# A change to a kernel

A Trainium2 kernel in raw Bass. Each change is traced through the code before it is run; then its result is given, and at the end why.

## The inputs

From the reference program:

~~~python
kernel_name = 'mk_seq_postln_d2_jaxref_r8_804cb2'
~~~

The reference program's inputs, by name, type and shape:

~~~text
L0_attn_x: float32 [2, 1024, 256]
L0_attn_w_qkv: float32 [256, 768]
L0_attn_w_out: float32 [256, 256]
L0_attn_b_out: float32 [256]
L0_ffn_W_up: float32 [1024, 256]
L0_ffn_W_gate: float32 [1024, 256]
L0_ffn_W_down: float32 [256, 1024]
L1_attn_Wq: float32 [256, 256]
L1_attn_Wkv: float32 [256, 128]
L1_attn_Wo: float32 [256, 256]
L1_attn_bo: float32 [256]
L1_ffn_w_gate: float32 [1024, 256]
L1_ffn_w_up: float32 [1024, 256]
L1_ffn_w_down: float32 [256, 1024]
~~~

## The kernel

This version passes the check below. Parts that the changes do not touch are left out, as marked.

~~~python
from contextlib import ExitStack
import numpy as np
import concourse.bass as bass
from concourse import mybir
ALU = mybir.AluOpType
ACT = mybir.ActivationFunctionType
AX = mybir.AxisListType
F32 = mybir.dt.float32
F32R = mybir.dt.float32r
BF16 = mybir.dt.bfloat16
P = 128
B, T, D = 2, 1024, 256
TOK = B * T
NT = TOK // P
TB = T // P
KD = D // P
H, HD = 16, 16
HG = 4
NG = H // HG
N = B * NG
E = 1024
KE = E // P
CH = 512
NC = TOK // CH
RING = 4
CT = CH // P
WIN, GLOB = 32, 64
PARTS = 3
Q_PART = (0, 0, 0, 1, 1, 2)
K_PART = (0, 1, 2, 0, 1, 0)
NPAIR = len(Q_PART)
BUFS = 3
NPOS = 9
# ... lines 34 to 39 left out
class Layer:
    def __init__(self, index):
        self.index = index
        self.first_row = 0 if index == 0 else NPOS
        self.score_rows = self.first_row + NPAIR * HD
        self.rows = self.score_rows + 2
        self.key_sets = HG if index == 0 else 3
        self.kv_width = D if index == 0 else D // HG
# ... lines 48 to 51 left out
def score_steps(qt):
    i0 = qt * P
    turn = max(GLOB, i0 + WIN)
    steps = [("left", a, b, 0) for a, b in cut(GLOB, turn)]
# ... lines 56 to 58 left out
    return sorted(steps, key=lambda s: s[1] // CH)
# ... lines 60 to 70 left out
def plan(layer, late, scores, values, ends):
    units = list(range(HG * TB)) if scores else []
# ... lines 73 to 76 left out
    steps, given = [], 0
# ... lines 78 to 100 left out
    return steps
def with_preparation(steps, nq):
    at = {2: [("gather", 0), ("turn_attn", 0), ("copy_attn", 0), ("gather", 1)],
          4: [("project", 0), ("add", 0), ("turn_attn", 1), ("copy_attn", 1)],
          6: [("project", 1), ("add", 1), ("normalise", 0)],
          8: [("turn_x", 0), ("high", 0), ("low", 0), ("normalise", 1)],
          10: [("turn_x", 1), ("high", 1), ("low", 1)]}
    out = []
    for step in steps:
        out.append(step)
# ... lines 111 to 117 stand in the diff
    x_loaded = [sem(f"x_loaded{c}") for c in range(NC)] if i == 0 else None
    ident_loaded = sem("ident_loaded") if i == 0 else None
    const_loaded = sem("const_loaded") if i == 0 else None
# ... lines 121 to 124 left out
    xt_dve = sem("xt_dve" + tag)
    proj_full = sem("proj_full" + tag)
    part1 = sem("part1_done" + tag)
# ... lines 128 to 134 stand in the diff
    cw_step = sem("cw_step" + tag)
    xc_ready = sem("xc_ready" + tag)
    ones_set = sem("ones_set" + tag)
    abs_sum = sem("abs_sum" + tag)
    total = sem("abs_total" + tag)
# ... lines 140 to 154 stand in the diff
            xct = sb(st, "xct", [P, KD, TOK], F32)
            xc = sb(st, "xc", [P, CT, D], F32)
            vt = sb(st, "vt", [P, B, T + GLOB], F32)
            cw = sb(st, "cw", [P, 4, NT], F32)
            units = [(b, m, c) for b in range(B) for m in (KD, 0, 1) for c in range(2)]
            v_units = list(range(B))
        turns = [(c, s, k) for c in range(NC) for s in range(1 + i) for k in range(KD)]
        def is_q(m):
            return m < KD
        def rows_of(m):
            return P if i == 0 or is_q(m) else L.kv_width
# ... lines 166 to 171 stand in the diff
            order = [("qk", u) for u in range(len(units))]
            order[4:4] = [("v", 0)]
            order += [("v", 1)]
# ... lines 175 to 186 stand in the diff
                cols = slice(c * CH, (c + 1) * CH)
                if i == 0 or is_q(m):
# ... lines 189 to 201 stand in the diff
                nc.gpsimd.memset(K.ones[:], 1.0).then_inc(ones_set, 1)
                nc.gpsimd.memset(K.power[:], -0.5).then_inc(ones_set, 1)
                pool.wait_ge(x_loaded[NC - 1], 16)
                for j, wt in enumerate(dram.ffn[0]):
                    wt = wt.rearrange("(k p) n -> p k n", p=P)
                    pool.dma_start(wf[:, j, :].rearrange("p (k n) -> p k n", k=wt.shape[1]), wt
                                   ).then_inc(ffn_loaded[j], 16)
                pool.dma_start(K.identb[:], dram.identb).then_inc(const_loaded, 16)
                pool.dma_start(K.tri[:], dram.tri).then_inc(const_loaded, 16)
                pool.dma_start(K.band[:], dram.band).then_inc(const_loaded, 16)
                for j in range(2):
                    pool.dma_start(K.bias[:, j, :], dram.bias[j].to_broadcast((P, D))).then_inc(const_loaded, 16)
                pool.wait_ge(const_loaded, 16 * 5)
        @block.scalar
        def _(act):
            if i == 0:
                act.dma_start(w[:], dram.wq[0].rearrange("(k p) n -> p k n", p=P)).then_inc(w_loaded, 16)
            else:
                act.dma_start(w[:, :, 0:D], dram.wq[1].rearrange("(k p) n -> p k n", p=P)).then_inc(w_loaded, 16)
                act.dma_start(w[:, :, D:NW], dram.wkv.rearrange("(k p) n -> p k n", p=P)).then_inc(w_loaded, 16)
                act.wait_ge(cw_step, 1)
                nc.scalar.activation(cw[:, 1, :], cw[:, 0, :], ACT.Exp, scale=-1.0).then_inc(cw_step, 1)
            for n, (c, s, k) in enumerate(turns):
                if k == 0:
                    act.wait_ge(xt_full, n + 1)
                    dst = xct if s else xt
                    nc.scalar.copy(dst[:, k, c * CH:(c + 1) * CH], ps[:, n % 2, :]).then_inc(xt_act, 1)
# ... lines 229 to 235 stand in the diff
                    if i == 0:
                        b, c = v_units[u]
                        for j in range(2):
                            nc.scalar.copy(K.v_all[:, b * NG:(b + 1) * NG, 2 * c + j, :],
                                           ps[:, 6 + u % 2, j * D:(j + 1) * D].rearrange("p (g d) -> p g d", g=NG)
                                           ).then_inc(v_done, 1)
                    else:
                        nc.scalar.copy(K.v_all[:, u * NG:(u + 1) * NG, :, :],
                                       ps[:, 6 + u, :].rearrange("p (t g d) -> p g t d", t=TB, g=NG)
                                       ).then_inc(v_done, 1)
                    continue
                b, m, c = units[u]
                r = rows_of(m)
# ... lines 249 to 255 stand in the diff
                    if c == 0:
                        nc.scalar.copy(vt[r:P, b, T:T + GLOB], ps[r:P, 2 + u % 4, 0:GLOB]).then_inc(vt_done, 1)
                if u >= 1:
                    second_part(u - 1)
            second_part(len(units) - 1)
        @block.vector
        def _(dve):
# ... lines 263 to 270 left out
            def scaled(c):
                if c >= 1:
                    dve.wait_ge(xt_full, turns.index((c - 1, 1, 1)) + 1)
                for t in range(CT):
                    nc.vector.tensor_scalar(xc[:, t, :], x[:, CT * c + t, :], cw[:, 3, CT * c + t:CT * c + t + 1],
                                            None, ALU.mult).then_inc(xc_ready, 1)
            for n, (c, s, k) in enumerate(turns):
                if i == 1 and s == 0 and k == 0:
                    scaled(c)
                if k == 1:
                    dve.wait_ge(xt_full, n + 1)
                    dst = xct if s else xt
                    nc.vector.tensor_copy(dst[:, k, c * CH:(c + 1) * CH], ps[:, n % 2, :]).then_inc(xt_dve, 1)
# ... lines 284 to 290 stand in the diff
                    j = piece
                    dve.wait_ge(ffn_loaded[j], 16)
                    nc.vector.tensor_reduce(wsum[:, j:j + 1], wf[:, j, :], AX.X, ALU.add,
                                            apply_absolute_value=True).then_inc(abs_sum, 1)
                elif piece == 3:
                    dve.wait_ge(total, 1)
                    nc.vector.tensor_scalar(K.scales[:], ps[:, 0, 0:3], 1.0 / (D * E), QUANT_EPS, ALU.mult,
                                            ALU.add).then_inc(tern, 1)
                    dve.wait_ge(tern, 1)
                    for s in range(2):
                        nc.vector.tensor_scalar(thr[:, s, :], K.scales[:], 0.5 - s, None, ALU.mult).then_inc(tern, 1)
# ... lines 302 to 311 stand in the diff
                        ternary(u - 1)
                    continue
                b, m, c = units[u]
                r = rows_of(m)
                dve.wait_ge(part1, u + 1)
                if u >= RING:
# ... lines 318 to 324 stand in the diff
        @block.tensor
        def _(pe):
# ... lines 327 to 342 left out
            for what, u in order:
# ... lines 344 to 367 left out
                b, m, c = units[u]
                if u >= 4:
                    pe.wait_ge(rest1, u - 3)
                    copies = sum((2 if cc == 0 else 1) for (_, mm, cc) in units[:u - 3] if mm == KD) if i else 0
                    if copies:
                        pe.wait_ge(vt_done, copies)
                src = xct if i == 1 and is_q(m) else xt
                t0 = b * T + c * CH
                for k in range(KD):
# ... lines 377 to 382 stand in the diff
    ps, attn, ident, identb, tri, band = K.ps, K.attn, K.ident, K.identb, K.tri, K.band
    R0, RS, RA = L.first_row, L.score_rows, L.rows
# ... lines 385 to 397 stand in the diff
    max_done = sem("max_done" + tag)
    m_high = sem("m_high" + tag)
# ... lines 400 to 408 left out
    evicted = sem("evicted" + tag)
    o_turned = sem("o_turned" + tag)
# ... lines 411 to 418 stand in the diff
        prob = sb(st, "prob" + tag, [P, 2, HG, CH], F32)
        wf = K.staging
        negm = sb(st, "negm" + tag, [P, NU], F32)
        mpart = sb(st, "mpart" + tag, [P, 2, P // 2], BF16)
        mrow = sb(st, "mrow" + tag, [P, P], BF16)
        ot = sb(st, "ot" + tag, [P, CH], F32)
        rec = sb(st, "rec" + tag, [P, 2, CT * HG], F32)
        first = plan(L, False, True, False, False)
        start = plan(L, False, True, True, False)
        steady = plan(L, True, True, True, False)
        final = with_preparation(plan(L, True, False, True, True), NQ)
        def all_groups(eng, step):
            step(0, 0, start)
            with eng.Fori(0, (N - 2) // BUFS) as turn_:
                for r in range(BUFS):
                    step(turn_ * BUFS + (r + 1), (r + 1) % BUFS, steady)
            step(N - 1, (N - 1) % BUFS, final)
# ... lines 436 to 451 stand in the diff
                sp.wait_ge(m_copied, n + 1)
                if i == 1 and n + 1 < N:
                    load_turn(n + 1)
# ... lines 455 to 484 stand in the diff
            def stage(n):
                buf = n % BUFS
                if i == 0:
                    nc.gpsimd.tensor_copy(vst[:, buf, :, :, 0:HD],
                                          K.v_all[:, n, :, :].rearrange("p t (h d) -> p t h d", h=HG)
                                          ).then_inc(v_staged, 1)
                else:
                    nc.gpsimd.tensor_copy(vst[:, buf, 0:TB, 0, 0:HD], K.v_all[:, n, :, :]).then_inc(v_staged, 1)
                    nc.gpsimd.tensor_copy(vst[0:GLOB, buf, TB, 0, 0:HD], K.v_all[0:GLOB, n, TB - 1, :]
# ... lines 494 to 499 left out
            for n in range(N - BUFS):
                if i == 1 and n < 3:
# ... lines 502 to 504 left out
                    pool.dma_start(wf[:].rearrange("p (k n) -> p k n", k=wt.shape[1]), wt).then_inc(w_loaded, 16)
                    pool.wait_ge(w_loaded, 16 * (n + 1))
                    nc.gpsimd.tensor_copy(K.wffn[:, n, 0, :], wf[:]).then_inc(w_cut, 1)
                    pool.wait_ge(w_cut, 2 * n + 1)
                    nc.gpsimd.tensor_tensor(K.wffn[:, n, 1, :], wf[:], K.wffn[:, n, 0, :].bitcast(F32),
                                            ALU.subtract).then_inc(w_cut, 1)
# ... lines 511 to 514 left out
        def score_banks(u):
            return ps[:, S_BANK + 2 * (u % 2):S_BANK + 2 * (u % 2) + 2, :].rearrange("p a c -> p (a c)")
        @block.vector
        def _(dve):
            def step(group, buf, steps):
                for what, k, later in steps:
                    n = group + later
                    if what == "max":
                        lo, hi = maximum_columns(L, k % TB)
                        dve.wait_ge(s_full, n * NU + (k + 1))
                        nc.vector.tensor_reduce(negm[:, k:k + 1], score_banks(k)[:, lo:hi], AX.X, ALU.max,
                                                negate=True).then_inc(max_done, 1)
                    elif what == "rows":
                        dve.wait_ge(max_done, n * NU + NU)
                        nc.vector.tensor_copy(mpart[:, 0, 0:NU], negm[:]).then_inc(m_high, 1)
                        dve.wait_ge(m_high, n + 1)
                        nc.vector.tensor_tensor(mpart[:, 1, 0:NU], negm[:], mpart[:, 0, 0:NU],
                                                ALU.subtract).then_inc(m_cut, 1)
                        dve.wait_ge(m_turned, n + 1)
                        if steps is not first:
                            dve.wait_ge(m_sent, n * 32)
                        nc.vector.tensor_copy(mrow[:], ps[:, SIDE, :].bitcast(BF16)[:, 0:P]).then_inc(m_copied, 1)
                    elif what == "norm":
# ... lines 538 to 540 left out
                        side = ps[:, SIDE, :].rearrange("p (a d) -> p a d", d=2 * HD)
                        nc.vector.reciprocal(rec[:, k, :], side[:, :, HD]).then_inc(o_rec, 1)
# ... lines 543 to 554 left out
        def _(act):
            def step(group, buf, steps):
                for what, k, later in steps:
                    n = group + later
                    if what == "exp":
                        half, kt = quads[k // HG]
                        lo, hi = columns_of(L, half, kt)
                        rows = key_tile(L, kt)[1]
                        q = k // HG
                        if k % HG == 0 and (q >= 2 or steps is not start):
                            act.wait_ge(values_done, n * NQ + (q - 1))
                        act.wait_ge(t_full, n * NX + (k + 1))
                        nc.scalar.activation(prob[0:rows, q % 2, k % HG, lo % CH:lo % CH + hi - lo],
                                             ps[0:rows, T_BANK + k % 2, lo % CH:lo % CH + hi - lo],
                                             ACT.Exp).then_inc(exp_done, 1)
                    elif what == "evict":
                        act.wait_ge(values_done, n * NQ + (last_quad[k] + 1))
                        if k == 1:
                            act.wait_ge(o_turned, n * 2 + 1)
# ... lines 574 to 580 stand in the diff
            def score(u, par):
                h, qt = u // TB, u % TB
                i0 = qt * P
                S = score_banks(u)
                q = qop[0:RS, par, h, i0:i0 + P]
                def mm(a, b, lhs, rhs, start):
                    return nc.tensor.matmul(S[:, a:b], lhs, rhs, start=start, stop=True, skip_group_check=True)
                if i == 0:
                    for a, b in cut(0, i0 + P):
                        mm(a, b, q, kop[0:RS, par, h, a:b], True)
# ... lines 591 to 602 left out
            def shifted(k, par):
# ... lines 604 to 606 left out
                j0, rows = key_tile(L, kt)
# ... lines 608 to 625 left out
            def values(qd, par):
# ... lines 627 to 636 left out
                for h in range(HG):
                    last = nc.tensor.matmul(ps[32 * h:32 * h + 32, O_BANK, lo % CH:lo % CH + hi - lo],
                                            vst[:, par, vt_, h % v_heads, :],
                                            prob[:, qd % 2, h, lo % CH:lo % CH + hi - lo],
                                            start=opening and not uniform, stop=True, skip_group_check=True)
                return last
            def step(group, buf, steps):
                for what, k, later in steps:
                    n = group + later
# ... lines 646 to 652 stand in the diff
                            pe.wait_ge(max_done, n * NU + (k - 1))
# ... lines 654 to 659 stand in the diff
                                            mpart[:].rearrange("p k u -> p (k u)"), identb[:]).then_inc(m_turned, 1)
                    elif what == "exp":
# ... lines 662 to 664 left out
                        if k >= 2 or steps is not start:
                            pe.wait_ge(exp_done, n * NX + (k - 1))
                        shifted(k, b).then_inc(t_full, 1)
                    elif what == "values":
# ... lines 669 to 673 left out
                        pe.wait_ge(exp_done, n * NX + HG * (k + 1))
                        values(k, b).then_inc(values_done, 1)
                    elif what == "norm":
                        pe.wait_ge(evicted, n * 2 + (k + 1))
                        if k == 1 and not (steps is final and later == 0):
                            pe.wait_ge(m_copied, n + 2)
                        elif k == 1 or steps is not start:
# ... lines 681 to 683 left out
                        for j in range(CT):
                            last = nc.tensor.transpose(ps[:, SIDE, j * P:(j + 1) * P], ot[:, j * P:(j + 1) * P],
                                                       ident[:])
# ... lines 687 to 694 stand in the diff
            for b in range(BUFS):
                used[b] = 1
            step(-1, -1, first)
            step(0, 0, start)
            with pe.Fori(0, (N - 2) // BUFS) as turn_:
                for r in range(BUFS):
                    used[(r + 2) % BUFS] = turn_ + (1 + (r + 2) // BUFS)
                    step(turn_ * BUFS + (r + 1), (r + 1) % BUFS, steady)
            step(N - 1, (N - 1) % BUFS, final)
class Preparation:
    STEPS = ("gather", "turn_attn", "copy_attn", "project", "add", "inverse", "normalise", "turn_x", "high", "low")
    def __init__(self, nc, sem, sb, stack, K, L):
        tag = str(L.index)
        self.nc, self.K = nc, K
        self.wo_loaded = sem("wo_loaded" + tag)
        self.residual = sem("residual" + tag)
        self.normed = sem("normed" + tag)
        self.gathered = sem("gathered" + tag)
        self.a_full = sem("a_full" + tag)
        self.a_done = sem("a_done" + tag)
        self.y_full = sem("y_full" + tag)
        self.n_full = sem("n_full" + tag)
        self.n_hi = sem("n_hi" + tag)
        self.n_lo = sem("n_lo" + tag)
        self.gate_full = sem("gate_full" + tag)
        self.added = [sem(f"added{tag}{s}") for s in range(2)]
        self.stat = [sem(f"stat{tag}{s}") for s in range(2)]
        self.mean_done = [sem(f"mean_done{tag}{s}") for s in range(2)]
        self.eps_done = [sem(f"eps_done{tag}{s}") for s in range(2)]
        self.rstd = [sem(f"rstd{tag}{s}") for s in range(2)]
        self.normal = [sem(f"normal{tag}{s}") for s in range(2)]
        self.stats = sb(stack, "stats" + tag, [P, 2, NT, 6], F32)
        self.mv = sb(stack, "mv" + tag, [P, 2, NT, 2], F32)
        self.inv = sb(stack, "inv" + tag, [P, 2, 2, NT], F32)
        self.wo = sb(stack, "wo" + tag, [P, KD, D], F32)
        self.ag = K.staging[:, 0:CT * D].rearrange("p (t d) -> p t d", t=CT)
        self.at = K.staging[:, CT * D:].rearrange("p (k c) -> p k c", k=KD)
        self.xs = sb(stack, "xs" + tag, [P, 2, 2, KD, CH], F32R)
    def bank(self, c, k):
        return self.K.ps[:, (0, 2, 6, 6)[c] + k, :]
    def dve(self, dve, what, c):
        nc, K = self.nc, self.K
        if what == "gather":
# ... lines 738 to 740 left out
            if c >= 1:
                dve.wait_ge(self.a_full, KD * c)
# ... lines 743 to 745 left out
        elif what == "copy_attn":
            if c >= 1:
                dve.wait_ge(self.y_full, 2 * c)
            for k in range(KD):
                dve.wait_ge(self.a_full, KD * c + k + 1)
                nc.vector.tensor_copy(self.at[:, k, :], self.bank(c, k)).then_inc(self.a_done, 1)
        elif what == "add":
            dve.wait_ge(self.residual, NT)
            for half in range(2):
                t0 = CT * c + 2 * half
                dst = K.x[:, t0:t0 + 2, :].rearrange("p t d -> p (t d)")
                dve.wait_ge(self.y_full, 2 * c + half + 1)
                nc.vector.tensor_tensor(dst, self.bank(c, half), dst, ALU.add).then_inc(self.added[0], 1)
            self.measure(dve, c, 0)
        elif what == "normalise":
            self.normalise(dve, c, 0)
        elif what == "low":
            for k in range(KD):
                dve.wait_ge(self.n_hi, c * KD + k + 1)
                nc.vector.tensor_tensor(self.xs[:, c % 2, 1, k, :], self.bank(c, k),
                                        self.xs[:, c % 2, 0, k, :].bitcast(F32), ALU.subtract).then_inc(self.n_lo, 1)
    def measure(self, dve, c, second):
        nc, x = self.nc, self.K.x
        for t in range(CT * c, CT * c + CT):
            dve.wait_ge(self.added[second], t // 2 + 1)
            nc.vector.bn_stats(self.stats[:, second, t, :], x[:, t, :]).then_inc(self.stat[second], 1)
        for t in range(CT * c, CT * c + CT):
            dve.wait_ge(self.stat[second], t + 1)
            nc.vector.bn_aggr(self.mv[:, second, t, :], self.stats[:, second, t, :]).then_inc(self.mean_done[second], 1)
    def normalise(self, dve, c, second):
        nc, x = self.nc, self.K.x
        dve.wait_ge(self.rstd[second], c + 1)
        for t in range(CT * c, CT * c + CT):
            nc.vector.tensor_scalar(x[:, t, :], x[:, t, :], self.mv[:, second, t, 0:1],
                                    self.inv[:, second, 1, t:t + 1], ALU.subtract, ALU.mult
                                    ).then_inc(self.normal[second], 1)
    def inverse(self, pool, c, second):
        nc = self.nc
        tiles = slice(CT * c, CT * c + CT)
        pool.wait_ge(self.mean_done[second], CT * (c + 1))
        nc.gpsimd.tensor_scalar(self.inv[:, second, 0, tiles], self.mv[:, second, tiles, 1], LN_EPS, 0.0, ALU.add,
                                ALU.add).then_inc(self.eps_done[second], 1)
        pool.wait_ge(self.eps_done[second], c + 1)
        nc.gpsimd.tensor_tensor(self.inv[:, second, 1, tiles], self.inv[:, second, 0, tiles], self.K.power[:],
                                ALU.pow).then_inc(self.rstd[second], 1)
    def act(self, act, what, c):
        nc = self.nc
        if what == "high":
            if c >= 2:
                act.wait_ge(self.gate_full, KE * (c - 1))
            for k in range(KD):
                act.wait_ge(self.n_full, c * KD + k + 1)
                nc.scalar.copy(self.xs[:, c % 2, 0, k, :], self.bank(c, k)).then_inc(self.n_hi, 1)
    def pe(self, pe, what, c):
        nc, K = self.nc, self.K
        if what == "turn_attn":
            pe.wait_ge(self.gathered, c + 1)
            if c == 3:
                pe.wait_ge(self.n_lo, KD * c)
# ... lines 805 to 809 left out
        elif what == "project":
            if c == 0:
                pe.wait_ge(self.wo_loaded, 16)
            pe.wait_ge(self.a_done, KD * (c + 1))
# ... lines 814 to 827 left out
def feed_forward(nc, sem, sb, K, L, dram, prep):
    i = L.index
    tag = str(i)
    ps, x = K.ps, K.x
# ... lines 832 to 845 left out
    with ExitStack() as st:
# ... lines 847 to 855 left out
        if last_layer:
            @block.sync
            def _(sp):
                for c in range(NC):
                    sp.wait_ge(prep.normal[1], CT * (c + 1))
                    sp.dma_start(out_dst[:, CT * c:CT * c + CT, :], x[:, CT * c:CT * c + CT, :]).then_inc(stored, 16)
                sp.wait_ge(stored, 16 * NC)
        @block.gpsimd
        def _(pool):
            for u in range(NC * KE):
                c, e = u // KE, u % KE
                pool.wait_ge(h_hi, u + 1)
                nc.gpsimd.tensor_tensor(hs[:, e, 1, :], hf[:, u % 2, :], hs[:, e, 0, :].bitcast(F32),
                                        ALU.subtract).then_inc(h_lo, 1)
# ... lines 870 to 876 left out
        def _(act):
            def round_hidden(u):
# ... lines 879 to 882 left out
                nc.scalar.copy(hs[:, e, 0, :], hf[:, u % 2, :]).then_inc(h_hi, 1)
            for u in range(NC * KE):
# ... lines 885 to 891 left out
                for what, k in between.get(u, ()):
                    prep.act(act, what, k)
            round_hidden(NC * KE - 1)
        @block.vector
        def _(dve):
            def add_second(c):
                for half in range(2):
                    t0 = CT * c + 2 * half
                    dst = x[:, t0:t0 + 2, :].rearrange("p t d -> p (t d)")
                    dve.wait_ge(down_full, 2 * c + half + 1)
                    nc.vector.scalar_tensor_tensor(out=dst, in0=ps[:, 4 + half, :],
                                                   scalar=K.scales[:, 2:3] if i == 0 else 1.0, in1=dst,
                                                   op0=ALU.mult, op1=ALU.add).then_inc(prep.added[1], 1)
                prep.measure(dve, c, 1)
            for u in range(NC * KE):
                c, e = u // KE, u % KE
                dve.wait_ge(gate_full, u + 1)
                dve.wait_ge(silu_done, u + 1)
                if u >= 2:
                    dve.wait_ge(h_lo, u - 1)
                nc.vector.scalar_tensor_tensor(out=hf[:, u % 2, :], in0=ps[:, 2 * (u % 2) + 1, :],
                                               scalar=K.scales[:, 1:2] if i == 0 else 1.0, in1=sg[:, u % 2, :],
                                               op0=ALU.mult, op1=ALU.mult).then_inc(hid, 1)
                for what, k in between.get(u, ()):
                    prep.dve(dve, what, k)
# ... lines 917 to 923 left out
        def _(pe):
            def unit(u):
                c, e = u // KE, u % KE
                if e == 0 and c >= 2:
                    pe.wait_ge(prep.n_lo, KD * (c + 1))
# ... lines 929 to 942 left out
            def down(c):
                pe.wait_ge(h_lo, KE * (c + 1))
                for half in range(2):
                    if c >= 1:
                        pe.wait_ge(prep.added[1], 2 * (c - 1) + half + 1)
# ... lines 948 to 964 left out
def build(nc, dram):
    layers = (Layer(0), Layer(1))
    dram.q_parts = [nc.dram_tensor(f"q_parts{i}", (PARTS, N, HD, HG * T), BF16, kind="Internal").ap()
                    for i in range(2)]
    dram.k_parts = [nc.dram_tensor(f"k_parts{i}", (PARTS, N, HD, layers[i].key_sets * T), BF16, kind="Internal").ap()
                    for i in range(2)]
    with ExitStack() as top:
        def sb(stack, name, shape, dt):
            return stack.enter_context(nc.sbuf_tensor(name, shape, dt))
        def sem(name):
            return top.enter_context(nc.semaphore(name))
        K = Chip()
        K.ps = top.enter_context(nc.psum_tensor("ps", [P, 8, CH], F32))
        K.x = sb(top, "x", [P, NT, D], F32)
        K.ident = sb(top, "ident", [P, P], F32)
        K.identb = sb(top, "identb", [P, P], BF16)
        K.tri = sb(top, "tri", [P, 2, P], BF16)
        K.band = sb(top, "band", [P, P + 2 * WIN], BF16)
        K.ones = sb(top, "ones", [P, P], F32)
        K.power = sb(top, "power", [P, CT], F32)
        K.scales = sb(top, "scales", [P, 3], F32)
        K.bias = sb(top, "bias", [P, 2, D], F32)
        for L in layers:
            with ExitStack() as layer:
                K.wffn = sb(layer, f"ffn_parts{L.index}", [P, 3, 1 + L.index, KD * E], F32R)
                K.attn = sb(layer, f"attn{L.index}", [P, N, TB, HG * HD], F32)
                K.staging = sb(layer, f"staging{L.index}", [P, KD * E], F32)
# ... lines 992 to 998 stand in the diff
    u = np.ascontiguousarray(a, np.float32).view(np.uint32)
    return ((u + 0x7FFF + ((u >> 16) & 1)) >> 16).astype(np.uint16)
def three_parts(a):
    parts = []
    for _ in range(PARTS):
# ... lines 1004 to 1007 left out
def constants():
    r = np.arange(P)
    tri = np.where(r[None, :] > r[:, None], -1e30, 0.0)
    c = np.arange(P + 2 * WIN)
    band = np.where(np.abs(c[None, :] - WIN - r[:, None]) <= WIN, -1e9, 0.0)
    pos = np.arange(T)
    high, low, unit = (pos // P * P).astype(np.float32), (pos % P).astype(np.float32), np.ones(T, np.float32)
    left = np.stack([high] * 3 + [low] * 3 + [unit] * 3)
    mixed = np.where(((pos - GLOB) // GLOB) % 2 == 0, 1.0, -1.0).astype(np.float32)
    kpos = np.stack([left, -left, left * mixed], axis=1)
    slopes = np.float32(2.0 ** (-(2.0 ** -(np.log2(H) - 3.0)))) ** np.arange(1, H + 1, dtype=np.float32)
    s = three_parts(slopes)
    g = three_parts(-(slopes[:, None] * pos[None, :].astype(np.float32)))
    qpos = np.stack([np.broadcast_to(a[:, None], (H, T)) for a in (*s, *s)] + g).astype(np.float32)
    late = (pos % P >= P // 2).astype(np.float32)
    def by_group(a):
        a = a.reshape(NPOS, NG, HG, T).transpose(1, 0, 2, 3)
        return np.concatenate([a] * B)
    return {
        "ident": np.eye(P, dtype=np.float32), "identb": bf16_bits(np.eye(P)),
        "tri": bf16_bits(np.stack([tri, tri.T], axis=1)), "band": bf16_bits(band), "kpos": bf16_bits(kpos),
        "qpos": bf16_bits(by_group(qpos)), "qturn": bf16_bits(by_group(2.0 * qpos * late)),
    }
def kernel(**inputs):
# ... lines 1032 to 1053 left out
    dram = Dram()
    dram.x, dram.out = t["x"], out
    dram.ident, dram.identb, dram.tri, dram.band = t["ident"], t["identb"], t["tri"], t["band"]
    dram.kpos, dram.qpos, dram.qturn = t["kpos"], t["qpos"], t["qturn"]
    dram.wq, dram.wkv = (t["w_qkv0"], t["w_q1"]), t["w_kv1"]
    dram.wo, dram.bias = (t["w_out0"], t["w_out1"]), (t["b_out0"], t["b_out1"])
    dram.ffn = ((t["up0"], t["gate0"], t["down0"]), (t["gate1"], t["up1"], t["down1"]))
# ... lines 1061 to 1063 left out
~~~

## The check

Each version is built for the chip and then run in the instruction-level simulator with its race detector on. The run must end, and the outputs must be finite and agree with the reference within bounds. A version can fail by a data race, a semaphore race, a deadlock, NaN or inf, wrong values, a read of memory that it has not written, or a refusal by the build. The simulator fills memory that was never written with NaN and refuses most reads of bytes that still belong to an earlier tile.

## Change 1, to the kernel above

~~~diff
--- before.py
+++ after.py
@@ -111,7 +111,7 @@
         if step[0] == "values" and step[2] == 0:
             out += [(what, c, 0) for what, c in at.get(step[1], ())]
     return out
-def project(nc, sem, sb, K, L, dram):
+def project(nc, sem, sb, K, L, dram, prep):
     i = L.index
     tag = str(i)
     ps, x, ident = K.ps, K.x, K.ident
@@ -128,7 +128,8 @@
     rest1 = sem("rest1_done" + tag)
     part2 = sem("part2_done" + tag)
     part3 = sem("part3_done" + tag)
-    sent = [sem(f"parts_sent{tag}{k}") for k in range(RING)]
+    operands = K.operands
+    sent = operands.sent
     v_full = sem("v_full" + tag)
     v_done = sem("v_done" + tag)
     vt_done = sem("vt_done" + tag)
@@ -140,15 +141,16 @@
     tern = sem("ternary_step" + tag)
     NW = 3 * D if i == 0 else D + 2 * L.kv_width
     with ExitStack() as st:
-        xt = sb(st, "xt" + tag, [P, KD, TOK], F32)
+        xt = K.attn[:].rearrange("p n t d -> p (n t d)").rearrange("p (k t) -> p k t", k=KD)
         w = sb(st, "wqkv" + tag, [P, KD, NW], F32)
-        part = sb(st, "part" + tag, [P, RING, PARTS, CH], BF16)
-        rest = sb(st, "rest" + tag, [P, RING, CH], F32)
+        part = [buf[:, BUFS - 1, :, :].rearrange("p h t -> p (h t)")[:, j * PARTS * CH:(j + 1) * PARTS * CH]
+                .rearrange("p (k c) -> p k c", k=PARTS) for buf in (K.qop, K.kop) for j in range(RING // 2)]
+        rest = K.staging[:].rearrange("p (r c) -> p r c", r=RING)
         if i == 0:
             wf = sb(st, "wffn", [P, 3, KD * E], F32)
             wsum = sb(st, "wsum", [P, 3], F32)
             thr = sb(st, "thr", [P, 2, 3], F32)
-            below = K.staging
+            below = prep.xs[:].rearrange("p r s k c -> p (r s k c)")[:, 0:KD * E]
             units = [(b, m, c) for b in range(B) for m in range(2 * KD) for c in range(2)]
             v_units = [(b, c) for b in range(B) for c in range(TB // 2)]
         else:
@@ -166,6 +168,8 @@
         def sent_before(u, k):
             return sum(1 if i == 0 or is_q(m) else L.key_sets
                        for w_, (_, m, _) in enumerate(units[:u]) if w_ % RING == k)
+        K.parts_in_dram = [16 * sent_before(len(units), k) for k in range(RING)]
+        half_way = len(units) // 2
         if i == 0:
             order = [o for u in range(0, len(units), 2) for o in (("qk", u), ("qk", u + 1), ("v", u // 2))]
         else:
@@ -175,12 +179,21 @@
         block = st.enter_context(nc.Block())
         @block.sync
         def _(sp):
-            if i == 0:
+            if i == 1:
+                operands.constants(sp, 0)
+                operands.constants(sp, 1)
+            else:
                 xv = dram.x.rearrange("(t p) d -> p t d", p=P)
                 sp.dma_start(ident[:], dram.ident).then_inc(ident_loaded, 16)
                 for c in range(NC):
                     sp.dma_start(x[:, CT * c:CT * c + CT, :], xv[:, CT * c:CT * c + CT, :]).then_inc(x_loaded[c], 16)
+                operands.constants(sp, 0)
+                operands.constants(sp, 1)
             for u, (b, m, c) in enumerate(units):
+                if u == half_way + 2:
+                    for k in range(RING):
+                        sp.wait_ge(sent[k], 16 * sent_before(half_way, k))
+                    operands.load(sp, 0)
                 sp.wait_ge(part3, u + 1)
                 sp.wait_ge(part2, u + 1)
                 r = rows_of(m)
@@ -189,13 +202,12 @@
                     g0 = b * NG + (m % KD) * (NG // KD)
                     dst = (dram.q_parts if is_q(m) else dram.k_parts)[i][:, g0:g0 + NG // KD]
                     dst = dst.rearrange("k g d (h t) -> (g d h) k t", t=T)[:, :, cols]
-                    sp.dma_start(dst, part[0:r, u % RING, :, :]).then_inc(sent[u % RING], 16)
+                    sp.dma_start(dst, part[u % RING][0:r, :, :]).then_inc(sent[u % RING], 16)
                 else:
                     dst = dram.k_parts[i][:, b * NG:(b + 1) * NG].rearrange("k g d (s t) -> s (g d) k t", t=T)
                     for s in range(L.key_sets):
-                        sp.dma_start(dst[s, :, :, cols], part[0:r, u % RING, :, :]).then_inc(sent[u % RING], 16)
-            for k in range(RING):
-                sp.wait_ge(sent[k], 16 * sent_before(len(units), k))
+                        sp.dma_start(dst[s, :, :, cols], part[u % RING][0:r, :, :]).then_inc(sent[u % RING], 16)
+            operands.load(sp, 1)
         if i == 0:
             @block.gpsimd
             def _(pool):
@@ -229,7 +241,7 @@
             def second_part(u):
                 r = rows_of(units[u][1])
                 act.wait_ge(rest1, u + 1)
-                nc.scalar.copy(part[0:r, u % RING, 1, :], rest[0:r, u % RING, :]).then_inc(part2, 1)
+                nc.scalar.copy(part[u % RING][0:r, 1, :], rest[0:r, u % RING, :]).then_inc(part2, 1)
             for what, u in order:
                 if what == "v":
                     act.wait_ge(v_full, u + 1)
@@ -249,7 +261,7 @@
                 act.wait_ge(proj_full, u + 1)
                 if u >= RING:
                     act.wait_ge(sent[u % RING], 16 * sent_before(u, u % RING))
-                nc.scalar.activation(part[0:r, u % RING, 0, :], ps[0:r, 2 + u % 4, :], ACT.Copy,
+                nc.scalar.activation(part[u % RING][0:r, 0, :], ps[0:r, 2 + u % 4, :], ACT.Copy,
                                      scale=0.25 if is_q(m) else 1.0).then_inc(part1, 1)
                 if i == 1 and not is_q(m):
                     nc.scalar.copy(vt[r:P, b, c * CH:(c + 1) * CH], ps[r:P, 2 + u % 4, :]).then_inc(vt_done, 1)
@@ -284,7 +296,7 @@
             def third_part(u):
                 r = rows_of(units[u][1])
                 dve.wait_ge(part2, u + 1)
-                nc.vector.tensor_tensor(part[0:r, u % RING, 2, :], rest[0:r, u % RING, :], part[0:r, u % RING, 1, :],
+                nc.vector.tensor_tensor(part[u % RING][0:r, 2, :], rest[0:r, u % RING, :], part[u % RING][0:r, 1, :],
                                         ALU.subtract).then_inc(part3, 1)
             def ternary(piece):
                 if piece < 3:
@@ -302,10 +314,10 @@
                 else:
                     j = piece - 4
                     dve.wait_ge(tern, 3 + 2 * j)
-                    nc.vector.tensor_scalar(below[:], wf[:, j, :], thr[:, 1, j:j + 1], None, ALU.is_lt).then_inc(tern, 1)
+                    nc.vector.tensor_scalar(below, wf[:, j, :], thr[:, 1, j:j + 1], None, ALU.is_lt).then_inc(tern, 1)
                     dve.wait_ge(tern, 4 + 2 * j)
                     nc.vector.scalar_tensor_tensor(out=K.wffn[:, j, 0, :], in0=wf[:, j, :], scalar=thr[:, 0, j:j + 1],
-                                                   in1=below[:], op0=ALU.is_gt, op1=ALU.subtract).then_inc(tern, 1)
+                                                   in1=below.bitcast(F32), op0=ALU.is_gt, op1=ALU.subtract).then_inc(tern, 1)
             for what, u in order:
                 if what == "v":
                     if i == 0 and u >= 1:
@@ -318,7 +330,7 @@
                     dve.wait_ge(part3, u - RING + 1)
                 nc.vector.scalar_tensor_tensor(
                     out=rest[0:r, u % RING, :], in0=ps[0:r, 2 + u % 4, :], scalar=0.25 if is_q(m) else 1.0,
-                    in1=part[0:r, u % RING, 0, :], op0=ALU.mult, op1=ALU.subtract).then_inc(rest1, 1)
+                    in1=part[u % RING][0:r, 0, :], op0=ALU.mult, op1=ALU.subtract).then_inc(rest1, 1)
                 if u >= 1:
                     third_part(u - 1)
             third_part(len(units) - 1)
@@ -377,6 +389,31 @@
                     last = nc.tensor.matmul(ps[:, 2 + u % 4, :], w[:, k, m * P:(m + 1) * P],
                                             src[:, k, t0:t0 + CH], start=(k == 0), stop=(k == KD - 1))
                 last.then_inc(proj_full, 1)
+class Operands:
+    def __init__(self, nc, sem, K, L, dram):
+        tag = str(L.index)
+        self.K, self.L, self.dram = K, L, dram
+        self.loaded = [sem(f"operands_loaded{tag}{k}") for k in range(BUFS)]
+        self.const_rows = sem("constant_rows" + tag)
+        self.sent = [sem(f"parts_sent{tag}{k}") for k in range(RING)]
+        self.loads = 2 * NPAIR + L.index
+        self.consts = BUFS * (1 + L.index)
+    def constants(self, sp, buf):
+        L, kop, kpos = self.L, self.K.kop, self.dram.kpos
+        sp.dma_start(kop[L.score_rows:L.rows, buf, :, :],
+                     kpos[NPOS - 2:NPOS, 0:1, :].to_broadcast((2, L.key_sets, T))).then_inc(self.const_rows, 16)
+        if L.index == 1:
+            sp.dma_start(kop[0:NPOS, buf, :, :], kpos).then_inc(self.const_rows, 16)
+    def load(self, sp, n):
+        L, qop, kop, buf = self.L, self.K.qop, self.K.kop, n % BUFS
+        for r in range(NPAIR):
+            rows = slice(L.first_row + HD * r, L.first_row + HD * (r + 1))
+            sp.dma_start(qop[rows, buf, :, :].rearrange("p h t -> p (h t)"),
+                         self.dram.q_parts[L.index][Q_PART[r], n]).then_inc(self.loaded[buf], 16)
+            sp.dma_start(kop[rows, buf, :, :].rearrange("p h t -> p (h t)"),
+                         self.dram.k_parts[L.index][K_PART[r], n]).then_inc(self.loaded[buf], 16)
+        if L.index == 1:
+            sp.dma_start(qop[0:NPOS, buf, :, :], self.dram.qpos[n]).then_inc(self.loaded[buf], 16)
 def attend(nc, sem, sb, K, L, dram, prep):
     i = L.index
     tag = str(i)
@@ -385,13 +422,12 @@
     quads = quads_of(L)
     NU, NX, NQ = HG * TB, HG * len(quads), len(quads)
     last_quad = [max(q for q in range(NQ) if quads[q][0] == half) for half in range(2)]
-    group_loads = 2 * NPAIR + i
+    operands, qop, kop = K.operands, K.qop, K.kop
+    loaded = operands.loaded
     S_BANK, T_BANK, O_BANK, SIDE = 0, 4, 6, 7
-    loaded = [sem(f"operands_loaded{tag}{k}") for k in range(BUFS)]
     turn_loaded = sem("turning_operand_loaded") if i == 1 else None
     fills = sem("constants_filled" + tag)
     FILLS = 2 + 2 * i
-    const_rows = sem("constant_rows" + tag)
     v_staged = sem("v_staged" + tag)
     residual = prep.residual
     s_full = sem("s_full" + tag)
@@ -411,8 +447,6 @@
     o_rec = sem("o_rec" + tag)
     normed = prep.normed
     with ExitStack() as st:
-        qop = sb(st, "qop" + tag, [P, BUFS, HG, T], BF16)
-        kop = sb(st, "kop" + tag, [P, BUFS, L.key_sets, T], BF16)
         turn = sb(st, "qturn", [P, HG, T], BF16) if i == 1 else None
         v_heads = HG if i == 0 else 1
         vst = sb(st, "vst" + tag, [P, BUFS, TB + i, v_heads, 2 * HD], F32)
@@ -436,16 +470,6 @@
         block = st.enter_context(nc.Block())
         @block.sync
         def _(sp):
-            def load(n):
-                buf = n % BUFS
-                for r in range(NPAIR):
-                    rows = slice(R0 + HD * r, R0 + HD * (r + 1))
-                    sp.dma_start(qop[rows, buf, :, :].rearrange("p h t -> p (h t)"),
-                                 dram.q_parts[i][Q_PART[r], n]).then_inc(loaded[buf], 16)
-                    sp.dma_start(kop[rows, buf, :, :].rearrange("p h t -> p (h t)"),
-                                 dram.k_parts[i][K_PART[r], n]).then_inc(loaded[buf], 16)
-                if i == 1:
-                    sp.dma_start(qop[0:NPOS, buf, :, :], dram.qpos[n]).then_inc(loaded[buf], 16)
             def load_turn(n):
                 sp.dma_start(turn[0:NPOS, :, :], dram.qturn[n]).then_inc(turn_loaded, 16)
             def send_rows(n):
@@ -455,30 +479,28 @@
                 for k in range(2):
                     sp.dma_start(qop[RS + k:RS + k + 1, n % BUFS, :, :].rearrange("o h t -> o (h t)"),
                                  mrow[k * P // 2:k * P // 2 + NU, :]).then_inc(m_sent, 16)
-            for buf in range(BUFS):
-                for v in range(L.key_sets):
-                    sp.dma_start(kop[RS:RA, buf, v, :], dram.kpos[NPOS - 2:NPOS, 0, :]).then_inc(const_rows, 16)
-                    if i == 1:
-                        sp.dma_start(kop[0:NPOS, buf, v, :], dram.kpos[:, v, :]).then_inc(const_rows, 16)
-            sp.wait_ge(fills, FILLS)
-            load(0)
             if i == 1:
+                sp.wait_ge(fills, 1)
                 load_turn(0)
+            for k in range(RING):
+                sp.wait_ge(operands.sent[k], K.parts_in_dram[k])
+            operands.constants(sp, BUFS - 1)
+            operands.load(sp, BUFS - 1)
             sp.dma_start(prep.wo[:], dram.wo[i].rearrange("(k p) n -> p k n", p=P)).then_inc(prep.wo_loaded, 16)
-            load(1)
             send_rows(0)
-            load(2)
             for n in range(N - 1):
                 if 1 <= n <= N - BUFS:
                     sp.wait_ge(values_done, n * NQ)
-                    load(n - 1 + BUFS)
+                    operands.load(sp, n - 1 + BUFS)
                 send_rows(n + 1)
         @block.gpsimd
         def _(pool):
-            nc.gpsimd.memset(vst[:], 1.0).then_inc(fills, 1)
-            nc.gpsimd.memset(mpart[:], 0.0).then_inc(fills, 1)
             if i == 1:
                 nc.gpsimd.memset(turn[:], 0.0).then_inc(fills, 1)
+                pool.wait_ge(fills, 1)
+            nc.gpsimd.memset(mpart[:], 0.0).then_inc(fills, 1)
+            nc.gpsimd.memset(vst[:], 1.0).then_inc(fills, 1)
+            if i == 1:
                 pool.wait_ge(fills, 3)
                 nc.gpsimd.memset(vst[GLOB:P, :, TB, :, :], 0.0).then_inc(fills, 1)
             pool.wait_ge(fills, FILLS)
@@ -574,7 +596,6 @@
                         nc.scalar.copy(ot[:], ps[:, O_BANK, :]).then_inc(evicted, 1)
                     elif what in Preparation.STEPS:
                         prep.act(act, what, k)
-            act.wait_ge(fills, FILLS)
             all_groups(act, step)
         @block.tensor
         def _(pe):
@@ -646,7 +667,11 @@
                     b = (buf + later) % BUFS
                     if what == "max":
                         if k == 0:
-                            pe.wait_ge(loaded[b], times_used(n, b) * (16 * group_loads))
+                            if steps is first:
+                                pe.wait_ge(operands.const_rows, 16 * (operands.consts // BUFS) * (BUFS - 1))
+                            elif steps is steady:
+                                pe.wait_ge(operands.const_rows, 16 * operands.consts)
+                            pe.wait_ge(loaded[b], times_used(n, b) * (16 * operands.loads))
                             if i == 1:
                                 pe.wait_ge(turn_loaded, n * 16 + 16)
                         if steps is not first or k >= 2:
@@ -654,6 +679,8 @@
                         score(k, b).then_inc(s_full, 1)
                     elif what == "rows":
                         pe.wait_ge(m_cut, n + 1)
+                        if steps is first:
+                            pe.wait_ge(fills, FILLS)
                         if steps is not first:
                             pe.wait_ge(normed, n * 2 - 1)
                         nc.tensor.transpose(ps[:, SIDE, :].bitcast(BF16)[:, 0:P],
@@ -687,8 +714,6 @@
                         last.then_inc(o_turned, 1)
                     elif what in Preparation.STEPS:
                         prep.pe(pe, what, k)
-            pe.wait_ge(fills, FILLS)
-            pe.wait_ge(const_rows, 16 * BUFS * L.key_sets * (1 + i))
             used = [0] * BUFS
             def times_used(n, b):
                 return used[b]
@@ -992,7 +1017,10 @@
                 prep = Preparation(nc, sem, sb, layer, K, L)
                 with ExitStack() as values:
                     K.v_all = sb(values, f"v_all{L.index}", [P, N, TB, L.kv_width // NG], F32)
-                    project(nc, sem, sb, K, L, dram)
+                    K.qop = sb(values, f"qop{L.index}", [P, BUFS, HG, T], BF16)
+                    K.kop = sb(values, f"kop{L.index}", [P, BUFS, L.key_sets, T], BF16)
+                    K.operands = Operands(nc, sem, K, L, dram)
+                    project(nc, sem, sb, K, L, dram, prep)
                     attend(nc, sem, sb, K, L, dram, prep)
                 feed_forward(nc, sem, sb, K, L, dram, prep)
 def bf16_bits(a):
~~~

### Trace

1. Hunks in order.
 - `project` gains `prep`. `sent` becomes `operands.sent`.
 - `xt` becomes a view of `K.attn`, `part` a list of views of buffer 2 of `qop`/`kop`, `rest` a view of `K.staging`, and `below` a view of `prep.xs`.
 - `K.parts_in_dram` and `half_way` are new.
 - SP in `project` issues `constants` for buffers 0 and 1, `load(0)` at `half_way + 2`, and `load(1)` last. Its final waits on `sent` go.
 - ACT and DVE index `part[u % RING]`.
 - Class `Operands` holds `loaded`, `const_rows`, `sent`, `loads` and `consts`.
 - `attend` loses its own `qop`/`kop`, `load`, constant DMAs and `group_loads`. SP waits for `sent`, then issues constants and load for buffer 2.
 - Pool's fills are reordered. ACT's `fills` wait goes, PE's moves to the first "rows", and PE's `const_rows` wait is split in two.
 - `build` allocates `qop`/`kop` before `project`.

2. Do the views fit? `K.attn` has 8*8*64 = 4096 fp32 per partition, and `xt` needs 2*2048 = 4096. `K.staging` has 2048, and `rest` needs 4*512 = 2048. A `qop` buffer has 4*1024 = 4096 bf16, and two parts need 2*3*512 = 3072. The layer 1 `kop` buffer has 3*1024 = 3072, an exact fit. `prep.xs` has 4096 elements and the view takes 2048. All are in bounds.

3. Space: layer 1 in `project` holds roughly 20.2 KiB global, 48 `wffn`, 16 `attn`, 8 staging, 19.3 prep, 4 `v_all`, 24+18 operands, and about 32 for `w`, `xct`, `xc`, `vt`. The sum is about 190 KiB. Layer 0 comes to about 182. The Trainium skill (SBUF) gives about 208 KiB usable, so there is room.

4. `below` is F32R now. `is_lt` writes only 0 or 1, which survive any rounding, and DVE reads them through `.bitcast(F32)` after `dve.wait_ge(tern, 4 + 2 * j)`. The printed prep steps write `xs` only in later blocks. Values are unchanged.

5. Does `load(0)` read DRAM before the parts land? In layer 0, units run b, m in 0..3, c in 0..1: 16 units, `half_way` 8, load at u = 10. Batch 0 is units 0..7, covering groups 0..3. `sent_before(8,k)` is 2 for each k, so SP waits for 32. Unit 8 on `sent[0]` may be in flight. It is issued after `part3` 9, which needs its `part1`, and ACT had waited `sent[0]` >= 32 before that. Hence no foreign increment can meet the wait. Rings 2 and 3 have no later DMA issued yet.

6. Layer 1: 12 units, `half_way` 6, load at u = 8. Ring 0 holds unit 0 (3 DMAs) and unit 4 (1), so 64. Unit 8 is not issued yet. Ring 2 needs 16 from unit 2. Unit 6's three DMAs follow ACT's wait for that 16. `load(1)` takes group 1, also batch 0. Closed by the same waits.

7. Reuse of buffer 2: parts may still be leaving when `project` ends. `attend` waits `sp.wait_ge(operands.sent[k], K.parts_in_dram[k])`, the full totals (64 each in layer 0), before `constants(sp, BUFS - 1)` and `load`. Those writes are ordered after the reads. Loads into buffers 0 and 1 touch different bytes.

8. Fills: in layer 1 Pool memsets `turn`, waits for 1, then does `mpart`, `vst`, waits 3, and does the last fill. SP's `wait_ge(fills, 1)` can be met only by the `turn` memset. PE reads `mpart` after `wait_ge(fills, FILLS)`. DVE's own start is in left-out lines 543 to 554 and is not judged. ACT reads neither `vst` nor `mpart`, so its lost wait costs nothing shown.

9. Which buffers does each plan touch? `first` scores n = 0 in buffer 0, `start` scores n = 1 in buffer 1, and `steady` at group 1 scores n = 2 in buffer 2. The full `const_rows` wait in `steady` precedes that, so buffer 2's constants are covered.

10. Now the partial wait, in `first`: `pe.wait_ge(operands.const_rows, 16 * (operands.consts // BUFS) * (BUFS - 1))`. Layer 0: `consts` = 3, so the wait is 32. Layer 1: `consts` = 6, so 64. Increments on the same semaphore: buffers 0 and 1 in `project` (32 or 64), and buffer 2 in `attend` (16 or 32 more). Is buffer 2's DMA held until PE has passed, or until the first ones have landed? SP waits `sent` only, plus `fills` in layer 1. Those are other semaphores: `sent` counts other DMAs, `fills` counts Pool's memsets. No printed line waits for `const_rows` between `constants(sp, 1)` and `constants(sp, BUFS - 1)`, and nothing that PE signals after its `const_rows` wait gates SP there.

11. Could the queue order save it? All of these go out on SP. The skill's DMA page says completion is not FIFO per issuing engine. It also says that two DMAs in flight on one semaphore can let a threshold pass early. The layer 0 constant DMA has an outer dimension of 2, so k = 2 and the sequencer adds 14 at once. Three of them give 42 >= 32 before any row need have landed. So buffer 2's increment can stand in for buffer 0's or 1's.

12. Do the later `loaded` waits repair this? They count `16 * operands.loads` on other semaphores, so they leave open what can meet the wait on `const_rows`. The score matmul in `first` reads only `kop[0:RS]`; the shifted one reads the constant rows. In layer 1 the score also reads position rows 0..8 from the constants, so the order matters there directly. In simulated time the early DMAs would probably have landed long before, so values would likely be right; the ordering of buffer 2's increments is what is missing.

13. Constants' shapes: `kpos[7:9, 0:1, :]` broadcast to (2, sets, 1024) matches `kop[RS:RA, buf]`; `kpos` (9, 3, 1024) matches `kop[0:9, buf]`. Both are legal and carry the old values.

14. Weighing: views, reuse, load order and space all close. What remains is the wait for 32 (64) on `const_rows`, while the third buffer's increments are issued unordered with it. It is met in layer 0 at PE's first "max". Elsewhere the code uses separate semaphores (`x_loaded[c]`, `loaded[buf]`, `ffn_loaded[j]`), waits for totals, or orders the later increments after the wait or after the counted ones (`sent`, steps 5 and 6). The forecast is a semaphore race; the residual doubt is whether the detector credits SP's DMAs with an order.

Verdict before the run: it fails with a semaphore race (chance of passing: 32 in 100).

### Result

The version failed with a semaphore race.

~~~text
SemaphoreRace: SP (I-525) increments semaphore 126:constant_rows0 from 32 to 48 and is not ordered after PE (I-2400)'s wait for it >= 32, which can be met by SP (I-57) (incremented it to 16), SP (I-58) (incremented it to 32) and also by SP (I-58) (incremented it to 32) and this update: on hardware the wait may pass after either.
~~~

## Trying a fix

Steps 10 and 11 found this fault. PE (I-2400) waits for `constant_rows0` >= 32, counting I-57 and I-58; buffer 2's I-525 takes it from 32 to 48, ordered after neither. SP must wait for the first two buffers' count before `operands.constants(sp, BUFS - 1)`; that covers both layers.

~~~diff
--- before.py
+++ after.py
@@ -485,4 +485,5 @@
             for k in range(RING):
                 sp.wait_ge(operands.sent[k], K.parts_in_dram[k])
+            sp.wait_ge(operands.const_rows, 16 * (operands.consts // BUFS) * (BUFS - 1))
             operands.constants(sp, BUFS - 1)
             operands.load(sp, BUFS - 1)
~~~

SP now waits for 32 in layer 0 and 64 in layer 1, exactly what `project` issued, so buffer 2's increments follow all those that PE counts. The needed DMAs are already issued, so no deadlock arises, and PE's full wait of 48 or 96 stays reachable. No space is added. The printed waits on `sent`, `loaded` and `fills` close. A second fault hidden by the early stop, perhaps around left-out lines, is the remaining risk. Chance of passing: 82 in 100.

The patched version failed with a data race.

~~~text
RaceCondition: Single-core race (core 0)
WRITE(mpart0) without proper synchronization with prior op WRITE(mpart0) which is Pool instruction #15, but this WRITE is only synchronized with Pool instructions through #14.
Prior Instruction I-631 :  PL Memset out=[dt.bfloat16@mpart0_set:[[128, 128], [1, 128]]] mode=Const constant=0  update:S[constants_filled0]++1
Current Instruction I-739 : DVE TensorCopy wait:S[max_done0]>=32 out=[dt.bfloat16@mpart0_set:[[128, 128], [1, 32]]] in=[dt.float32@negm0_set:[[32, 128], [1, 32]]]  update:S[m_high0]++1
~~~

### A second try, on top of the first

The semaphore race no longer shows; a fault it hid does. Pool's I-631 memsets all of `mpart0` as Pool instruction #15. DVE's I-739, the copy of `negm` into 32 columns, also writes it, but is synchronized only through #14. It waits for `max_done0` >= 32, which counts DVE's own reductions. Before change 1, PE waited for `fills` before its first score, so DVE's wait on `s_full` carried the memset's order. The change moved that wait to PE's "rows", which runs after `m_cut`, hence after DVE's two writes of `mpart`. A late memset could erase them. DVE must wait for the fills itself before the first copy. Later groups follow in DVE's program order. `FILLS` is a total, so no later increment meets it, and PE's scores may still start early.

~~~diff
--- before.py
+++ after.py
@@ -550,4 +550,6 @@
                     elif what == "rows":
                         dve.wait_ge(max_done, n * NU + NU)
+                        if steps is first:
+                            dve.wait_ge(fills, FILLS)
                         nc.vector.tensor_copy(mpart[:, 0, 0:NU], negm[:]).then_inc(m_high, 1)
                         dve.wait_ge(m_high, n + 1)
~~~

DVE's first write of `mpart` now follows every fill: 2 in layer 0, 4 in layer 1. Pool's printed fills depend only on `fills`, so no cycle arises, and the total leaves no uncounted increment. Among the other filled tiles, `turn` is ordered through SP's wait and `turn_loaded`, and `vst` through Pool's wait before staging. The risk left is an access in left-out lines that leaned on the removed early waits, or a fault in layer 1. Chance of passing: 83 in 100.

The patched version passed the check.

The runs show that the first wait alone ended the semaphore report and left the data race, and that the two waits together pass the check. The second wait was not tested alone, and the patched version was not run on a chip. It cures the faults. Because `fills` is shared, the second wait also orders DVE's first `mpart` copy after the `vst` fills, which that copy does not touch. The first try's "The printed waits on `sent`, `loaded` and `fills` close" was false: DVE had no ordering after the `mpart` memset.

## Why change 1 failed

An increment that a wait did not count is safe when it is ordered after that wait, or after the increments that the wait counted; the semaphore message reports one ordered after neither. Before the change, PE waited for the total, `16 * BUFS * L.key_sets * (1 + i)` = 192 in layer 0, so no increment was spare.

The second race has its own rule: two engines' accesses to the same bytes, at least one of them a write, must be ordered. A fill must therefore be ordered before every read or write of its bytes that is meant to come after it, directly or through other engines' waits.

Harm from the semaphore race on a chip is unclear. The Trainium skill's DMA page warns against sharing a semaphore between DMAs in flight. It also says a DMA engine's increment lands after all of that DMA engine's earlier writes, so SP's full `sent` waits probably already cover the earlier constant rows. Not run.

The trace in hindsight. The forecast was right, and by the right cause, which step 10 decided. Step 11 is probably false in "Three of them give 42 >= 32 before any row need have landed". 3 * 14 is 42, but the third DMA is issued only after the full `sent` counts, which by the strongly ordered increment likely put the earlier rows in place.

Step 8 left DVE to left-out lines, yet the printed "rows" step writes `mpart` with no `fills` wait, and the old chains through PE's early wait and SP's wait before `load(0)` are gone. The first try's run showed that race, and the patched version passes with a DVE wait there. Step 14 is therefore false in "What remains is the wait for 32 (64) on `const_rows`": the `mpart` race remained too. Step 12's "the shifted one reads the constant rows" rests on left-out lines. The result settles step 14's doubt about SP's order.

To carry over. When a wait for a semaphore's total is split so that an earlier wait asks for part of it, list every later increment of that semaphore and find what orders each one after the partial wait or after the increments that it counts. When a block-start wait moves to a later step or goes, check each engine that reads or writes the guarded tile and find what still orders each access after the fill.
